# Layer 0 on the Vector engine: a new order for building picks, selecting gathered rows and adding window sums

A Trainium2 kernel in raw Bass, reviewed for correctness before it was run.

## The reference

~~~python
import numpy as np
import jax
import jax.numpy as jnp
def _softmax(x, axis=-1):
    return jax.nn.softmax(x, axis=axis)
def _gelu(x):
    return jax.nn.gelu(x, approximate=True)
def _silu(x):
    return jax.nn.silu(x)
def _sigmoid(x):
    return jax.nn.sigmoid(x)
def _layernorm(x, axis=-1, eps=1e-05):
    m = jnp.mean(x, axis=axis, keepdims=True)
    v = jnp.var(x, axis=axis, keepdims=True)
    return (x - m) / jnp.sqrt(v + eps)
def _scatter_add(tgt, idx, src, axis=0):
    return tgt.at[idx].add(src)
def _segment_sum(src, seg, n):
    return jax.ops.segment_sum(src, seg, n)
kernel_name = 'mk_gnn_preln_d2_gnn_r8_14eea4'
def setup_inputs(seed: int=0):
    np.random.seed(seed)
    _w = jnp.asarray
    def _rec_inputs():
        import jax
        import jax.numpy as jnp
        _gk = jax.random.key(seed)
        x = -0.0005121 + 1.001 * jax.random.normal(jax.random.fold_in(_gk, 1), (12500, 32), jnp.float32)
        src = jax.random.randint(jax.random.fold_in(_gk, 2), (400000,), 0, 12500, jnp.int32)
        dst = jax.random.randint(jax.random.fold_in(_gk, 3), (400000,), 0, 12500, jnp.int32)
        _o = jnp.argsort(dst, stable=True)
        src = src[_o]
        dst = dst[_o]
        edge_attr_32 = 0.000216709 + 1.00012 * jax.random.normal(jax.random.fold_in(_gk, 11), (400000, 32), jnp.float32)
        edge_attr_4 = 0.000714719 + 1.00021 * jax.random.normal(jax.random.fold_in(_gk, 12), (400000, 4), jnp.float32)
        edge_weight = 0.000452788 + 0.999756 * jax.random.normal(jax.random.fold_in(_gk, 14), (400000,), jnp.float32)
        return (x, src, dst, edge_attr_32, edge_attr_4, edge_weight)
    x, src, dst, edge_attr_32, edge_attr_4, edge_weight = _rec_inputs()
    def _L0_gnn_setup():
        import jax, jax.numpy as jnp
        import numpy as np
        N_NODES = 12500
        N_EDGES = 200000
        D_FEAT = 32
        key = jax.random.key(seed)
        k1, k2, k3 = jax.random.split(key, 3)
        x = jax.random.normal(k1, (N_NODES, D_FEAT), dtype=jnp.float32)
        a = jax.random.randint(k2, (2, N_EDGES), 0, N_NODES, dtype=jnp.int64)
        e = jax.random.normal(k3, (N_EDGES,), dtype=jnp.float32)
        return {'x': x, 'a': a, 'e': e}
    _L0_gnn_all = _L0_gnn_setup()
    _L0_gnn_in = {k: v for k, v in _L0_gnn_all.items() if k in ()}
    del _L0_gnn_all
    def _L1_gnn_setup():
        import jax, jax.numpy as jnp
        import numpy as np
        MUL = 8
        N_NODES = 12500
        N_EDGES = 100000
        EDGE_DIM = 32
        MLP_DIM = 64
        W_NUMEL = 4 * MUL * MUL
        ALPHA = 0.25
        C110 = 1.0 / np.sqrt(3.0)
        SI_SCALE = 1.0 / np.sqrt(MUL)
        key = jax.random.key(seed)
        ks = jax.random.split(key, 10)
        node_attr = jax.random.normal(ks[0], (N_NODES, 4 * MUL), dtype=jnp.float32)
        edge_index = jax.random.randint(ks[1], (2, N_EDGES), 0, N_NODES, dtype=jnp.int64)
        edge_sh = jax.random.normal(ks[2], (N_EDGES, 4), dtype=jnp.float32)
        edge_feat = jax.random.normal(ks[3], (N_EDGES, EDGE_DIM), dtype=jnp.float32)
        W1 = jax.random.normal(ks[4], (EDGE_DIM, MLP_DIM), dtype=jnp.float32) / np.sqrt(EDGE_DIM)
        b1 = jnp.zeros((MLP_DIM,), dtype=jnp.float32)
        W2 = jax.random.normal(ks[5], (MLP_DIM, W_NUMEL), dtype=jnp.float32) / np.sqrt(MLP_DIM)
        b2 = jnp.zeros((W_NUMEL,), dtype=jnp.float32)
        si_w0 = jax.random.normal(ks[6], (MUL, MUL), dtype=jnp.float32)
        si_w1 = jax.random.normal(ks[7], (MUL, MUL), dtype=jnp.float32)
        return {'node_attr': node_attr, 'edge_index': edge_index, 'edge_sh': edge_sh, 'edge_feat': edge_feat, 'W1': W1, 'b1': b1, 'W2': W2, 'b2': b2, 'si_w0': si_w0, 'si_w1': si_w1}
    _L1_gnn_all = _L1_gnn_setup()
    _L1_gnn_in = {k: v for k, v in _L1_gnn_all.items() if k in ('W1', 'b1', 'W2', 'b2', 'si_w0', 'si_w1')}
    del _L1_gnn_all
    return {'x': x, 'src': src, 'dst': dst, 'edge_attr_32': edge_attr_32, 'edge_attr_4': edge_attr_4, 'edge_weight': edge_weight, 'L1_gnn_W1': _L1_gnn_in['W1'], 'L1_gnn_b1': _L1_gnn_in['b1'], 'L1_gnn_W2': _L1_gnn_in['W2'], 'L1_gnn_b2': _L1_gnn_in['b2'], 'L1_gnn_si_w0': _L1_gnn_in['si_w0'], 'L1_gnn_si_w1': _L1_gnn_in['si_w1']}
def reference(x, src, dst, edge_attr_32, edge_attr_4, edge_weight, L1_gnn_W1, L1_gnn_b1, L1_gnn_W2, L1_gnn_b2, L1_gnn_si_w0, L1_gnn_si_w1):
    import jax
    import jax.numpy as jnp
    def _L0_gnn_ref(x, a, e):
        import jax, jax.numpy as jnp
        import numpy as np
        N_NODES = 12500
        N_EDGES = 200000
        D_FEAT = 32
        src = a[0]
        tgt = a[1]
        msgs = x[src] * e[:, None]
        out = jax.ops.segment_sum(msgs, tgt, num_segments=x.shape[0])
        return out
    def _L1_gnn_ref(node_attr, edge_index, edge_sh, edge_feat, W1, b1, W2, b2, si_w0, si_w1):
        import jax, jax.numpy as jnp
        import numpy as np
        MUL = 8
        N_NODES = 12500
        N_EDGES = 100000
        EDGE_DIM = 32
        MLP_DIM = 64
        W_NUMEL = 4 * MUL * MUL
        ALPHA = 0.25
        C110 = 1.0 / np.sqrt(3.0)
        SI_SCALE = 1.0 / np.sqrt(MUL)
        n = node_attr.shape[0]
        e = edge_sh.shape[0]
        h = jax.nn.relu(edge_feat @ W1 + b1)
        w = (h @ W2 + b2).reshape(e, 4, MUL, MUL)
        w_000, w_011, w_101, w_110 = (w[:, 0], w[:, 1], w[:, 2], w[:, 3])
        s = node_attr[:, :MUL]
        v = node_attr[:, MUL:].reshape(n, MUL, 3)
        src, dst = (edge_index[0], edge_index[1])
        s_e = s[src]
        v_e = v[src]
        sh0 = edge_sh[:, 0]
        sh1 = edge_sh[:, 1:4]
        m0 = ALPHA * (jnp.einsum('ei,eio->eo', s_e * sh0[:, None], w_000) + C110 * jnp.einsum('eim,em,eio->eo', v_e, sh1, w_110))
        m1 = ALPHA * (jnp.einsum('ei,em,eio->eom', s_e, sh1, w_011) + jnp.einsum('eim,eio->eom', v_e * sh0[:, None, None], w_101))
        out0 = jax.ops.segment_sum(m0, dst, num_segments=n)
        out1 = jax.ops.segment_sum(m1.reshape(e, MUL * 3), dst, num_segments=n).reshape(n, MUL, 3)
        out0 = out0 + SI_SCALE * (s @ si_w0)
        out1 = out1 + SI_SCALE * jnp.einsum('nim,io->nom', v, si_w1)
        return jnp.concatenate([out0, out1.reshape(n, MUL * 3)], axis=-1)
    edge_index = jnp.stack([src, dst])
    h = jnp.maximum(_layernorm(x, axis=-1), 0.0)
    x = x + _L0_gnn_ref(h, edge_index, edge_weight)
    h = jnp.maximum(_layernorm(x, axis=-1), 0.0)
    x = x + _L1_gnn_ref(h, edge_index, edge_attr_4, edge_attr_32, L1_gnn_W1, L1_gnn_b1, L1_gnn_W2, L1_gnn_b2, L1_gnn_si_w0, L1_gnn_si_w1)
    return x
_drawn_inputs = setup_inputs
def setup_inputs(seed=0):
    import zlib
    import numpy as np
    out = dict(_drawn_inputs(seed))
    spreads = {'L1_gnn_b1': (0.0, 0.1), 'L1_gnn_b2': (0.0, 0.1)}
    factors = {}
    for name, (base, spread) in spreads.items():
        noise = np.random.default_rng([zlib.crc32(name.encode()), seed]).standard_normal(out[name].shape)
        drawn = base * np.exp(spread * noise) if base else spread * noise
        out[name] = jnp.asarray(drawn.astype(out[name].dtype))
    for name, factor in factors.items():
        out[name] = (out[name] * factor).astype(out[name].dtype)
    return out
~~~

## The kernel before

This version passed the check below.

Parts that the change does not touch are left out, as marked.

~~~python
from contextlib import ExitStack
import concourse.bass as bass
from concourse import mybir
P = 128
G = 6
SUP = G * P
HALF = SUP // 2
WIN = 32
R0 = 6
R1 = 6
MUL = 8
D = 4 * MUL
HID = 64
BLK = MUL * MUL
WN = 4 * BLK
PC = 5 * MUL
VEC = 2 * MUL
TILE = MUL * PC + 3 * MUL
C110 = 3 ** -0.5
PEG = 3
PERIOD = 3
EXTRA = 2
SLOTS = PERIOD + EXTRA
BATCH = PERIOD
PE1 = R1 - 1
GB = 7
GT = G - 1
PAIR = 2
JG = 4
EPS = 1e-5
# ... lines 31 to 34 left out
ALU = mybir.AluOpType
ACT = mybir.ActivationFunctionType
AX = mybir.AxisListType.X
def largest_divisor(n, most):
    return max(k for k in range(1, most + 1) if n % k == 0)
def gnn_two_layers(nc, x, src_t, src_pe, src_last, dst_flat, dst_t, ew_t, ft_sh, sh_one, w1_2, b1_2, w2_2, si_mat, iota,
                   rows, ident, stacked, b2_2, marks, out):
    N = x.shape[0]
    T = src_t.shape[1]
    S = T // G
    NP = largest_divisor(N, 125)
    J = N // NP
    GR = J // JG
    GU = largest_divisor(GR, 5)
    CH = GR // GU
    SPP = largest_divisor(S, 125)
    SK = S // SPP
    NPE = src_pe.shape[0]
    KP = largest_divisor(NPE, P)
    KK = NPE // KP
    NWIN = -(-N // WIN)
    AW = NWIN * WIN + WIN
    NC = -(-N // (GB * P))
    KD = NC * GB * D
    DIV_BITS, DIV_BY = 10, 147
# ... lines 60 to 63 left out
    def gathered_by_pool(r):
        return GT - 1 if r % PERIOD < EXTRA else GT
    def first_pick(b, r):
        return b * (R0 // PERIOD * SLOTS) + r // PERIOD * SLOTS + 2 * (r % PERIOD)
# ... lines 68 to 75 left out
    def arrivals(b, r):
        return 16 * (G + b * (GT if on_pe(r) else G))
    def before(b, r, ring, k):
        return b + (r - k) // ring, (r - k) % ring
    with ExitStack() as ctx:
        def sb(name, shape, dt=F32):
            return ctx.enter_context(nc.sbuf_tensor(name, shape, dt))
        def psum(name, shape):
            return ctx.enter_context(nc.psum_tensor(name, shape, F32))
        def sem(name):
            return ctx.enter_context(nc.semaphore(name))
        def sems(name, ring):
            return [sem(f"{name}{r}") for r in range(ring)]
        h0_dram = nc.dram_tensor("h0_table", [N, D], F32).ap()
        h1_dram = nc.dram_tensor("h1_table", [N, D], F32).ap()
        base_dram = nc.dram_tensor("base_table", [S], I32).ap()
        key_dram = nc.dram_tensor("key_table", [NPE, 1, P], F32).ap()
        span_dram = nc.dram_tensor("span_table", [S], I32).ap()
# ... lines 94 to 102 left out
        fold_ps = w_ps[:].rearrange("p q k n -> p (q k) n")
        total0_ps = [fold_ps[0:D, PEG + 1, 0:WIN], hp_ps[0:D, 0:WIN]]
        hidden_ps = w_ps[:, 1, 2, 0:HALF]
        iota_ps = sc_ps[:, TILE:TILE + WIN]
# ... lines 107 to 195 left out
        idx_in, ew_in = ([sem(f"{n}{part}") for part in ("first", "rest")] for n in ("idx_in_", "ew_in_"))
        msg0_ready, sum0_ready, acc0_done = sem("msg0_ready"), sem("sum0_ready"), sem("acc0_done")
        keys_in = sems("keys_in", R0 // BATCH)
        table_padded, split_act, split_dve = (sem(n) for n in ("table_padded", "split_act", "split_dve"))
# ... lines 200 to 213 left out
        prod_step, msg1_ready, sum1_ready, sum1_reduced, sum1_folded, acc1_done = (
            sem(n) for n in ("prod_step", "msg1_ready", "sum1_ready", "sum1_reduced", "sum1_folded", "acc1_done"))
        def supertiles(eng, ring, body, lag=0, written_out=0):
            full = S // ring - written_out
            for s in range(ring):
                body(0, s, s)
            with eng.Fori(1, full) as b:
                for r in range(ring):
                    body(b, r, None)
            for s in range(full * ring, S + lag):
                body(s // ring, s % ring, s)
        def groups(eng, body):
# ... lines 226 to 245 left out
        NR = len(in_rows(NP))
# ... lines 247 to 251 left out
        def _(sp):
# ... lines 253 to 290 left out
            def load_keys(b, r, s):
                n, count = b * R0 + r, BATCH if s is None else min(BATCH, S - s)
                if s is None or s >= R0:
                    sp.wait_ge(pick_ready, first_pick(b - 1, r) + SLOTS)
# ... lines 295 to 303 left out
            def load0(b, r, s):
# ... lines 305 to 310 left out
                if s == R0 - 1:
# ... lines 312 to 318 left out
                    sp.dma_start(ew_all[:, rest_cols], ew_t[:, rest_cols]).then_inc(ew_in[1], 16)
            supertiles(sp, R0, load0)
            def wide_loads(layer, loads):
                with if_wide(sp):
# ... lines 323 to 330 left out
            def load1(b, r, s):
                n = b * R1 + r
                if r % 2 == 0:
                    if s is None or s >= R1:
# ... lines 335 to 337 left out
                        sp.nop(nofuse=True)
                    pair = s // 2 if s is not None else b * (R1 // 2) + r // 2
                    sp.dma_start(ft_sh_sb[:, r // 2, :], ft_sh[pair]).then_inc(ft_in[r // 2], 16)
                def load_keys1(first, at, count):
                    sp.dma_start(key1[:, at:at + count, :], key_dram[bass.ds(first + at, count)].rearrange("s a e -> a s e")
                                 .to_broadcast([P, count, P])).then_inc(keys1_in[at // BATCH], 16)
                at, count = (0, BATCH) if r == R1 - 2 else (BATCH, PE1 - BATCH)
                if r >= R1 - 2 and (s is None or s - r + R1 < S):
                    if s == R1 - 2:
# ... lines 347 to 354 left out
                    load_keys1(n - r + R1, at, count)
            supertiles(sp, R1, load1, written_out=1)
            wide_loads(1, [(ft_sh_sb[0:2 * D, 0, 0:HALF], ft_sh[:, :, 0:HALF].rearrange("s (q k) e -> (s q) k e", q=2)),
                           (ft_sh_sb[:, 0, HALF:HALF + G * 4], sh_one)])
# ... lines 359 to 365 left out
        def _(pool):
# ... lines 367 to 384 left out
            pool.memset(table[:, N // P * D:KD], 0.0).then_inc(table_padded, 1)
            supertiles(pool, R0, gathers(R0, h0_dram, idx0_ready, z0_in, sum0_ready, lambda r, s: gathered_by_pool(r)))
            def wide_gathers(layer, rows, loads):
                with if_wide(pool):
# ... lines 389 to 396 left out
            def pool_stages(layer):
                pool.wait_ge((acc0_done, acc1_done)[layer], S)
                with if_wide(pool):
                    pool.wait_ge(wide_free[layer], S + 1)
# ... lines 401 to 410 left out
            def tiles1(r, s):
                return GT if on_pe(r) and (s is None or s >= R1) else G
            supertiles(pool, R1, gathers(R1, h1_dram, idx1_ready, z1_in, msg1_ready, tiles1), written_out=1)
            wide_gathers(1, h1_dram, 3)
            pool_stages(1)
        @block.scalar
        def _(act):
# ... lines 418 to 461 left out
            def weigh(b, r, s):
# ... lines 463 to 475 left out
                if s is None or s + R0 < S:
                    copy_indices(n + R0, r, idx0_ready)
            supertiles(act, R0, weigh, written_out=1)
            act.wait_ge(acc0_done, S)
            with if_wide(act):
                act.wait_ge(wide_free[0], S + 1)
# ... lines 482 to 521 left out
            def edge_rows(b, r, s):
# ... lines 523 to 548 left out
                if s is None or s + 1 < S:
                    prepare(n + 1, *before(b, r, R1, -1), None if s is None else s + 1)
                if s is None or s + R1 < S:
                    copy_indices(n + R1, r, idx1_ready)
                if s == 1:
                    act.wait_ge(table1_in, 16 * (1 + (N % P > 0)))
                    for half in table_halves:
                        nc.scalar.activation(parts_flat[:, 0, half], table[:, half], ACT.Copy).then_inc(split1_act, 1)
            supertiles(act, R1, edge_rows, written_out=1)
            act.wait_ge(acc1_done, S)
            with if_wide(act):
# ... lines 560 to 576 left out
        def _(pe):
            def sum0(b, r, s):
# ... lines 579 to 592 left out
                if s is None or s >= 4:
                    v = (r - 4) % R0
                    pe.wait_ge(msg0_ready, n - 3)
                    if s is None or s >= 6:
                        pe.wait_ge(acc0_done, n - 5)
                    for u in range(G):
                        mm = pe.matmul(total0_ps[v % 2], z[:, v, u, :], onehot[:, v, u, :],
                                       start=(u == 0), stop=(u == G - 1))
                    mm.then_inc(sum0_ready, 1)
            supertiles(pe, R0, sum0, lag=4)
            def wide_sums(layer, before, sums):
                with if_wide(pe):
                    with pe.Fori(0, S) as n:
                        before(n)
                        with pe.Fori(0, NWIN) as w:
                            pe.wait_ge(wide_hot[layer], n * NWIN + w + 1)
                            pe.nop(nofuse=True)
                            sums(n * NWIN + w).then_inc(wide_sum[layer], 1)
            def wide_sums0(turn):
                for u in range(G):
                    mm = pe.matmul(total0_ps[0], z[:, 0, u, :], onehot[:, 0, u, :],
                                   start=(u == 0), stop=(u == G - 1))
                return mm
# ... lines 616 to 633 left out
            def turn(n, k, first, g):
                pe.wait_ge(feat_staged, n + 1)
                if first:
                    pe.wait_ge(added[0], GR)
                else:
                    pe.wait_ge(si_added, n - GU + 1)
                pe.transpose(fold_ps[:, k, 0:NP], feat[0:NP, k], id_sb[0:NP, 0:NP]).then_inc(turned, 1)
# ... lines 641 to 648 left out
            def weight_bank(q, k):
                return w_ps[:, 0, 2, :] if k == 2 else w_ps[:, q, k, :]
            def bias(q, k, rows):
                pe.matmul(weight_bank(q, k), ones_sb[rows, :], b2_rows[rows, :], start=True, stop=False)
# ... lines 653 to 655 left out
            def weights(n, q, turn):
                low, high = halves
                tile_weights(q, 2, turn, halves[turn], 2, False).then_inc(half_ready, 1)
                if turn:
# ... lines 660 to 662 left out
                    tile_weights(q, 1, 1, high, 1, True)
                else:
                    tile_weights(q, 1, 0, high, 0, False)
                    tile_weights(q, 0, 0, low, 0, False)
# ... lines 667 to 682 left out
            def edge_layer(b, r, s):
# ... lines 684 to 690 left out
                if s is None or s < S:
# ... lines 692 to 704 left out
                    weights(n, q, q).then_inc(wts_ready, 1)
                bt, t = before(b, r, R1, -2)
                if on_pe(t) and (s is None or R1 <= s + 2 < S):
                    i = nth(bt, t)
# ... lines 709 to 723 left out
                if s is None or 2 <= s <= S + 1:
# ... lines 725 to 727 left out
                    window_sums(v, v % 3).then_inc(sum1_ready, 1)
            supertiles(pe, R1, edge_layer, lag=3, written_out=1)
            def wide_weights(n):
                pe.wait_ge(wide_in[1], (n + 1) * 48)
# ... lines 732 to 746 left out
        def _(dve):
            def view(t):
                return t[0:NP, 0:J * D].rearrange("p (j d) -> p j d", d=D)
            per = J // CH
            def chunk_columns(t, c):
                return view(t)[:, c * per:(c + 1) * per, :]
            def chunk_stats(t, c):
                return t[:, c * per:(c + 1) * per]
            def centre(of, turn, c, ready, at):
                dve.wait_ge(ready, at)
                nc.vector.tensor_reduce(chunk_stats(st_sum, c), chunk_columns(of, c), AX, ALU.add).then_inc(norm_step[c], 1)
                dve.wait_ge(norm_step[c], turn * 6 + 1)
                nc.vector.tensor_scalar(chunk_stats(st_neg, c), chunk_stats(st_sum, c), -1.0 / D, None, ALU.mult
                                        ).then_inc(norm_step[c], 1)
                dve.wait_ge(norm_step[c], turn * 6 + 2)
                nc.vector.tensor_tensor(chunk_columns(big, c), chunk_columns(of, c),
                                        chunk_stats(st_neg, c).unsqueeze(2).to_broadcast([NP, per, D]),
                                        ALU.add).then_inc(norm_step[c], 1)
                dve.wait_ge(norm_step[c], turn * 6 + 3)
                nc.vector.tensor_tensor(chunk_columns(squares, c), chunk_columns(big, c), chunk_columns(big, c), ALU.mult
                                        ).then_inc(norm_step[c], 1)
                dve.wait_ge(norm_step[c], turn * 6 + 4)
                nc.vector.tensor_reduce(chunk_stats(st_var, c), chunk_columns(squares, c), AX, ALU.add
                                        ).then_inc(norm_step[c], 1)
                dve.wait_ge(norm_step[c], turn * 6 + 5)
                nc.vector.tensor_scalar(chunk_stats(st_eps, c), chunk_stats(st_var, c), 1.0 / D, EPS, ALU.mult, ALU.add
                                        ).then_inc(var_ready, 1)
            def normalise(turn, c):
                dve.wait_ge(std_ready, turn * CH + c + 1)
                nc.vector.reciprocal(chunk_stats(st_inv, c), chunk_stats(st_std, c)).then_inc(norm_step[c], 1)
                dve.wait_ge(norm_step[c], turn * 6 + 6)
                nc.vector.scalar_tensor_tensor(
                    chunk_columns(big, c), chunk_columns(big, c), 0.0,
                    chunk_stats(st_inv, c).unsqueeze(2).to_broadcast([NP, per, D]),
                    ALU.max, ALU.mult).then_inc(h_ready, 1)
            block_bits = P.bit_length() - 1
            def group_number(to, of, steps, first):
                groups_i = to.bitcast(I32)
                nc.vector.tensor_scalar(groups_i, of, block_bits, None, ALU.logical_shift_right).then_inc(steps, 1)
                dve.wait_ge(steps, first + 1)
                nc.vector.tensor_scalar(groups_i, groups_i, DIV_BY, None, ALU.mult).then_inc(steps, 1)
                dve.wait_ge(steps, first + 2)
                nc.vector.tensor_scalar(groups_i, groups_i, DIV_BITS, None, ALU.logical_shift_right).then_inc(steps, 1)
                dve.wait_ge(steps, first + 3)
            for c in range(CH):
                centre(x_sb, 0, c, x_in[c], 16 * NR)
                if c >= 1:
                    normalise(0, c - 1)
            normalise(0, CH - 1)
            dve.wait_ge(part_in, 16 + 16 * len(in_rows(KP)))
            group_number(key_group, key_part, key_cut, 0)
            nc.vector.scalar_tensor_tensor(key_low, key_group, -float(GB * P), key_part, ALU.mult, ALU.add).then_inc(key_cut, 1)
            dve.wait_ge(dst_in, 16 * len(in_rows(SPP)))
            dst_s = dst_sb.rearrange("p (k e) -> p k e", k=SK)
            nc.vector.tensor_reduce(least[:], dst_s, AX, ALU.min).then_inc(reduced, 1)
            nc.vector.tensor_reduce(most[:], dst_s, AX, ALU.max).then_inc(reduced, 1)
            dve.wait_ge(reduced, 2)
            nc.vector.tensor_copy(least_i[:], least[:]).then_inc(table_ready, 1)
            nc.vector.tensor_tensor(span_i[:], most[:], least[:], ALU.subtract).then_inc(table_ready, 1)
            group_number(group_of[:], group_of[:].bitcast(I32), groups_cut, 0)
            nc.vector.tensor_copy(group_of[:], group_of[:].bitcast(I32)).then_inc(groups_cut, 1)
            def split_table(parts_cut, rest_cut):
                for h, half in enumerate(table_halves):
                    dve.wait_ge(parts_cut, h + 1)
                    nc.vector.tensor_tensor(parts_flat[:, 1, half], table[:, half], parts_flat[:, 0, half].bitcast(F32),
                                            ALU.subtract).then_inc(rest_cut, 1)
            split_table(split_act, split_dve)
            def split_bias():
                dve.wait_ge(w2_scaled, 2)
                first, second = b2_rest[:, 0], b2_rest[:, 1]
                nc.vector.tensor_copy(b2_rows[:], b2_sb).then_inc(bias_step, 1)
                dve.wait_ge(bias_step, 1)
                nc.vector.tensor_tensor(first, b2_sb, b2_rows[:], ALU.subtract).then_inc(bias_step, 1)
                dve.wait_ge(bias_step, 2)
                nc.vector.tensor_copy(b2_rows[:], first).then_inc(bias_step, 1)
                dve.wait_ge(bias_step, 3)
                nc.vector.tensor_tensor(second, first, b2_rows[:], ALU.subtract).then_inc(bias_step, 1)
                nc.vector.tensor_scalar(b2_sb, b2_sb, marks_sb[:, 0:1], None, ALU.mult).then_inc(bias_step, 1)
                dve.wait_ge(bias_step, 5)
                nc.vector.scalar_tensor_tensor(first, first, marks_sb[:, 1:2], b2_sb, ALU.mult, ALU.add).then_inc(bias_step, 1)
                dve.wait_ge(bias_step, 6)
                nc.vector.scalar_tensor_tensor(b2_rows[:], second, marks_sb[:, 2:3], first, ALU.mult, ALU.add
                                               ).then_inc(bias_ready, 1)
            def tile_columns(t, n):
                return t[:, bass.ds(n * G, G)]
            def one_hots(n, r, slots):
                return nc.vector.tensor_tensor(
                    onehot[:, r], slots.unsqueeze(1).to_broadcast([P, G, WIN]),
                    tile_columns(rel_sb, n).unsqueeze(2).to_broadcast([P, G, WIN]), ALU.is_equal)
            def first_column(n):
                return dve.value_load(base_row[0:1, bass.ds(n, 1)], min_val=0, max_val=N - 1)
            def take_sums(n, s, base, done, total_ps):
                if s is None or s >= 1:
                    dve.wait_ge(done, n)
                at = acc[:, bass.ds(base, WIN)]
                nc.vector.tensor_tensor(at, at, total_ps, ALU.add).then_inc(done, 1)
            def make_picks(b, r, s):
                whole = s is None or s - r % BATCH + BATCH <= S
                dve.wait_ge(keys_in[r // BATCH], b * 32 + (32 if whole else 16))
                for e in range(picks_of(r)):
                    i, k = first_pick(b, r) + e, (first_pick(0, r) + e) % SLOTS
                    if s is None or s >= PERIOD:
                        dve.wait_ge(picked, i - SLOTS + 1)
                    nc.vector.tensor_tensor(pick[:, k], rows_ps.unsqueeze(2).to_broadcast([P, GB, P]),
                                            key[:, R0 + extra_row(0, r) if e else r].unsqueeze(1).to_broadcast([P, GB, P]),
                                            ALU.is_equal).then_inc(pick_ready, 1)
            def select_group(b, r, e):
                i, k = first_pick(b, r) + e, (first_pick(0, r) + e) % SLOTS
                of = extra_row(b, r) + S if e else b * R0 + r
                done = i * 2
                nc.vector.tensor_tensor(group_hot[:], iota_ps[:, 0:NC], group_of[:, bass.ds(of, 1)].to_broadcast([P, NC]),
                                        ALU.is_equal).then_inc(group_step, 1)
                dve.wait_ge(picked, i + 1)
                dve.wait_ge(group_step, done + 1)
                nc.vector.tensor_tensor(group_prod, fold_ps[:, pick_banks[k], 0:NC * D].rearrange("p (c d) -> p d c", d=D),
                                        group_hot[:].unsqueeze(1).to_broadcast([P, D, NC]), ALU.mult
                                        ).then_inc(group_step, 1)
                dve.wait_ge(group_step, done + 2)
                nc.vector.tensor_reduce(z[:, r, GT - e, :], group_prod, AX, ALU.add
                                        ).then_inc(selected, 1)
            def window_slots():
                dve.wait_ge(dstt_in, 16)
                dve.wait_ge(tab_in, 48)
                nc.vector.tensor_tensor(rel_sb[:].rearrange("p (s g) -> p s g", g=G),
                                        rel_sb[:].bitcast(I32).rearrange("p (s g) -> p s g", g=G),
                                        base_bc[:].unsqueeze(2).to_broadcast([P, S, G]),
                                        ALU.subtract).then_inc(rel_ready, 1)
                dve.wait_ge(rel_ready, 1)
            def widest_span():
                nc.vector.tensor_reduce(span_max[:], span_row, AX, ALU.max).then_inc(span_ready, 1)
            def layer0(b, r, s):
                n = b * R0 + r
                if s == 0:
                    dve.wait_ge(consts_ready, 2)
                    dve.wait_ge(groups_cut, 4)
                if s is None or s < S:
                    make_picks(b, r, s)
                if s is None or 3 <= s <= S + 2:
                    bv, v = before(b, r, R0, 3)
                    if s == 3:
                        window_slots()
                    one_hots(n - 3, v, iota_ps)
                    for e in range(picks_of(v)):
                        select_group(bv, v, e)
                if s is None or s >= 5:
                    if s == 5:
                        dve.wait_ge(cleared, 2)
                    base = first_column(n - 5)
                    dve.wait_ge(sum0_ready, n - 4)
                    take_sums(n - 5, None if s is None else s - 5, base, acc0_done, total0_ps[(r - 5) % 2])
                if s == R0 - 1:
                    widest_span()
                    split_bias()
            supertiles(dve, R0, layer0, lag=5)
            def wide_supertiles(layer, before, last_add, total_ps, between=lambda turn: None):
                free, stepped, hot, summed = wide_free[layer], wide_step[layer], wide_hot[layer], wide_sum[layer]
                added = wide_added[layer]
                with if_wide(dve):
                    dve.wait_ge(last_add, S)
                    dve.nop(nofuse=True)
                    dve.engine_nop().then_inc(free, 1)
                    with dve.Fori(0, S) as n:
                        dve.wait_ge(wide_z[layer], (n + 1) * 16 * G)
                        dve.nop(nofuse=True)
                        before(n)
                        rel = tile_columns(rel_sb, n)
                        nc.vector.tensor_scalar(wide_near[:], rel, float(WIN), float(2 * AW), ALU.is_lt, ALU.mult
                                                ).then_inc(stepped, 1)
                        nc.vector.tensor_tensor(wide_dst[:], rel, base_bc[:, bass.ds(n, 1)].to_broadcast([P, G]),
                                                ALU.add).then_inc(stepped, 1)
                        dve.wait_ge(stepped, n * 3 + 2)
                        nc.vector.tensor_tensor(wide_dst[:], wide_dst[:], wide_near[:], ALU.add).then_inc(stepped, 1)
                        dve.wait_ge(stepped, n * 3 + 3)
                        dve.nop(nofuse=True)
                        with dve.Fori(0, NWIN) as w:
                            turn = n * NWIN + w
                            nc.vector.tensor_tensor(
                                onehot[:, 0], iota_sb[:].unsqueeze(1).to_broadcast([P, G, WIN]),
                                wide_dst[:].unsqueeze(2).to_broadcast([P, G, WIN]), ALU.is_equal).then_inc(hot, 1)
                            between(turn)
                            dve.wait_ge(summed, turn + 1)
                            dve.nop(nofuse=True)
                            nc.vector.tensor_scalar(wide_dst[:], wide_dst[:], float(-WIN), None, ALU.add
                                                    ).then_inc(added, 1)
                            at = acc[:, bass.ds(w * WIN, WIN)]
                            nc.vector.tensor_tensor(at, at, total_ps, ALU.add).then_inc(added, 1)
                            dve.wait_ge(added, turn * 2 + 2)
                            dve.nop(nofuse=True)
                        dve.engine_nop().then_inc(free, 1)
            def wide_messages0(n):
                nc.vector.tensor_tensor(z[:, 0], z[:, 0], tile_columns(ew_all, n).unsqueeze(2).to_broadcast([P, G, D]),
                                        ALU.mult)
            wide_supertiles(0, wide_messages0, acc0_done, total0_ps[0])
            def group_columns(t, n):
                return t[0:NP, bass.ds(n * JG * D, JG * D)]
            def add_folded(layer, to, n, k):
                dve.wait_ge(folded[layer], n + 1)
                nc.vector.tensor_tensor(group_columns(to, n), group_columns(x_sb, n), fold_ps[0:NP, k, 0:JG * D],
                                        ALU.add).then_inc(added[layer], 1)
            for n in range(GR):
                add_folded(0, squares, n, n % GU)
                if n % GU == GU - 1:
                    c = n // GU
                    centre(squares, 1, c, added[0], n + 1)
                    if c >= 1:
                        normalise(1, c - 1)
            normalise(1, CH - 1)
            def add_si(n, k, first, g):
                dve.wait_ge(si_done, n + 1)
                nc.vector.tensor_tensor(group_columns(x_sb, n), group_columns(x_sb, n), fold_ps[0:NP, k, P:P + JG * D],
                                        ALU.add).then_inc(si_added, 1)
            groups(dve, add_si)
            STEPS = 4
            def reduce_sums(k):
                nc.vector.tensor_reduce(reduced_sb[:, k, :, 0], sums_scalar, mybir.AxisListType.XY, ALU.add)
                return nc.vector.tensor_reduce(reduced_sb[:, k, :, 1:4].rearrange("p o m -> p m o"), sums_vector,
                                               AX, ALU.add)
            def products(n, r, q, v, place, select, reduce):
                def step(i):
                    dve.wait_ge(prod_step, n * STEPS + i)
                cf = coef[:, q].rearrange("p g i c -> p (g i) c")
                scalar_out = prod[:, v, :, 0:MUL * VEC].rearrange("p g (i b o) -> p g i b o", i=MUL, b=2)
                vector_out = prod[:, v, :, MUL * VEC:MUL * PC].rearrange("p g (i m o) -> p g i m o", i=MUL, m=3)
                last_out = prod[:, v, :, MUL * PC:TILE].rearrange("p g (m o) -> p g m o", m=3)
                z_g = z[:, r].rearrange("p g (i c) -> p g i c", c=4)
                sh1 = sh_of(r)[:, :, 1:4]
                dve.wait_ge(scalars_ready, n + 1)
                nc.vector.tensor_tensor(vsh[:], z_g[:, :, :, 1:4], sh1.unsqueeze(2).to_broadcast([P, G, MUL, 3]),
                                        ALU.mult).then_inc(prod_step, 1)
                step(1)
                nc.vector.tensor_reduce(cf[:, :, 0], vsh[:].rearrange("p g i m -> p (g i) m"), AX, ALU.add
                                        ).then_inc(prod_step, 1)
                dve.wait_ge(wts_ready, n + 1)
                def scalar_products(wts, tiles):
                    return nc.vector.tensor_tensor(
                        p011[:, tiles], wts[:, :, 2 * MUL:3 * MUL].rearrange("p (g o) i -> p g o i", o=MUL),
                        scalars[:, q, tiles].unsqueeze(2).to_broadcast([P, tiles.stop - tiles.start, MUL, MUL]), ALU.mult)
                def vector_rows(wts, tiles):
                    e = slice(tiles.start * MUL, tiles.stop * MUL)
                    shape = [P, tiles.stop - tiles.start, MUL, 3, MUL]
                    nc.vector.tensor_tensor(
                        vector_out[:, tiles],
                        wts[:, :, 3 * MUL:4 * MUL].rearrange("p (g i) o -> p g i o", i=MUL).unsqueeze(3).to_broadcast(shape),
                        cf[:, e, 2:5].rearrange("p (g i) m -> p g i m", i=MUL).unsqueeze(4).to_broadcast(shape), ALU.mult)
                def scalar_rows(wts, tiles):
                    e = slice(tiles.start * MUL, tiles.stop * MUL)
                    shape = [P, tiles.stop - tiles.start, MUL, 2, MUL]
                    return nc.vector.tensor_tensor(
                        scalar_out[:, tiles],
                        wts[:, :, 0:2 * MUL].rearrange("p (g i) (b o) -> p g i b o", i=MUL, b=2),
                        cf[:, e, 0:2].rearrange("p (g i) b -> p g i b", i=MUL).unsqueeze(4).to_broadcast(shape), ALU.mult)
                first_tiles, last_tiles = slice(0, G - PAIR), slice(G - PAIR, G)
                scalar_products(last_wts_ps, last_tiles)
                dve.wait_ge(coef_ready, n + 1)
                vector_rows(last_wts_ps, last_tiles)
                step(2)
                scalar_rows(last_wts_ps, last_tiles).then_inc(last_wts_used, 1)
                scalar_products(wts_ps[q], first_tiles).then_inc(prod_step, 1)
                vector_rows(wts_ps[q], first_tiles)
                place()
                scalar_rows(wts_ps[q], first_tiles).then_inc(wts_used, 1)
                step(3)
                nc.vector.tensor_reduce(t011[:], p011[:], AX, ALU.add
                                        ).then_inc(prod_step, 1)
                select()
                reduce()
                step(4)
                nc.vector.tensor_tensor(last_out, t011[:].unsqueeze(2).to_broadcast([P, G, 3, MUL]),
                                        sh1.unsqueeze(3).to_broadcast([P, G, 3, MUL]), ALU.mult).then_inc(msg1_ready, 1)
            def make_pick1(b, r, s):
                bt, t = before(b, r, R1, -4)
                i = nth(bt, t)
                dve.wait_ge(keys1_in[t // BATCH], bt * 16)
                if s is None or s + 4 >= 2 * R1:
                    dve.wait_ge(picked1, nth(b, 1) if t == PE1 - 1 else i - PE1 + 1)
                nc.vector.tensor_tensor(pick[:, t], rows_ps.unsqueeze(2).to_broadcast([P, GB, P]),
                                        key1[:, t].unsqueeze(1).to_broadcast([P, GB, P]), ALU.is_equal
                                        ).then_inc(pick1_ready, 1)
            def select_group1(b, r):
                bt, v = before(b, r, R1, -2)
                i = nth(bt, v)
                nc.vector.tensor_tensor(group1_hot[:], iota_sb[:, 0:NC], group_of[:, bass.ds(b * R1 + r + 2, 1)].to_broadcast([P, NC]),
                                        ALU.is_equal).then_inc(group1_step, 1)
                dve.wait_ge(picked1, i + 1)
                dve.wait_ge(group1_step, i * 2 + 1)
                by_group = picked_ps.rearrange("p (c d) -> p d c", d=D)
                nc.vector.tensor_tensor(group1_prod, by_group, group1_hot[:].unsqueeze(1).to_broadcast([P, D, NC]), ALU.mult
                                        ).then_inc(group1_step, 1)
            def sum_groups1(b, r):
                bt, v = before(b, r, R1, -2)
                dve.wait_ge(group1_step, nth(bt, v) * 2 + 2)
                nc.vector.tensor_reduce(z[:, v, GT, :], group1_prod, AX, ALU.add
                                        ).then_inc(selected1, 1)
            def layer1(b, r, s):
                n = b * R1 + r
                q = r % 2
                base = []
                def place():
                    if s is None or s >= 3:
                        base.append(first_column(n - 3))
                selects = on_pe((r + 2) % R1) and (s is None or R1 <= s + 2 < S)
                def select():
                    if selects:
                        select_group1(b, r)
                def reduce():
# ... lines 1052 to 1055 left out
                    if s is None or s >= 3:
                        take_sums(n - 3, None if s is None else s - 3, base[0], acc1_done, total1_ps)
                    if on_pe((r + 4) % R1) and (s is None or R1 <= s + 4 < S):
                        make_pick1(b, r, s)
# ... lines 1060 to 1065 left out
                if s is None or s < S:
                    products(n, r, q, r % 3, place, select, reduce)
                else:
                    place()
                    reduce()
            supertiles(dve, R1, layer1, lag=3, written_out=1)
            def wide_messages1(n):
                dve.wait_ge(wide_in[1], (n + 1) * 48)
# ... lines 1074 to 1080 left out
def kernel(**inputs):
# ... lines 1082 to 1085 left out
    N, E = a["x"].shape[0], a["src"].shape[0]
    S = -(-E // (SUP * R1)) * R1
    spare = S * SUP - E
    def padded(t, last=False):
        more = np.broadcast_to(t[-1:], (spare, *t.shape[1:])) if last else np.zeros((spare, *t.shape[1:]), t.dtype)
        return np.concatenate([t, more])
    src, dst = padded(a["src"], True), padded(a["dst"], True)
# ... lines 1093 to 1101 left out
    w2_2 = np.tile(by_input(a["L1_gnn_W2"]), (2, 1))
    b2_2 = np.tile(by_input(a["L1_gnn_b2"]), (P, 2))
# ... lines 1104 to 1110 left out
    stacked = np.tile(alpha * np.eye(WIN, dtype=np.float32), (P // WIN, 1))
# ... lines 1112 to 1121 left out
    arrays = {
# ... lines 1123 to 1131 left out
        "iota": np.tile(np.arange(WIN, dtype=np.float32), (P, 1)),
# ... lines 1133 to 1138 left out
    for name, v in arrays.items():
        v = np.ascontiguousarray(v)
        sent[f"in_{name}"] = v
        args.append(nc.dram_tensor(f"in_{name}", v.shape, mybir.dt.from_np(v.dtype), kind="ExternalInput").ap())
    args.append(nc.dram_tensor("out_0", (N, D), F32, kind="ExternalOutput").ap())
# ... lines 1144 to 1147 left out
~~~

## The change

The Vector engine's layer-0 stage builds the picks of supertile n+1 in step n, so the Tensor engine finds its pick operands ready one step earlier. The addition of window sums to `acc` moves one supertile later, from n-5 to n-6. By then the Tensor engine has normally finished that sum, and the Vector engine should not stall on `sum0_ready`. The lag of the loop grows from 5 to 6 so that the last sums are still taken.

~~~diff
--- before.py
+++ after.py
@@ -878,27 +878,29 @@
                 n = b * R0 + r
                 if s == 0:
                     dve.wait_ge(consts_ready, 2)
                     dve.wait_ge(groups_cut, 4)
-                if s is None or s < S:
+                if s == 0:
                     make_picks(b, r, s)
                 if s is None or 3 <= s <= S + 2:
                     bv, v = before(b, r, R0, 3)
                     if s == 3:
                         window_slots()
                     one_hots(n - 3, v, iota_ps)
                     for e in range(picks_of(v)):
                         select_group(bv, v, e)
-                if s is None or s >= 5:
-                    if s == 5:
+                if s is None or s + 1 < S:
+                    make_picks(*before(b, r, R0, -1), None if s is None else s + 1)
+                if s is None or s >= 6:
+                    if s == 6:
                         dve.wait_ge(cleared, 2)
-                    base = first_column(n - 5)
-                    dve.wait_ge(sum0_ready, n - 4)
-                    take_sums(n - 5, None if s is None else s - 5, base, acc0_done, total0_ps[(r - 5) % 2])
+                    base = first_column(n - 6)
+                    dve.wait_ge(sum0_ready, n - 5)
+                    take_sums(n - 6, None if s is None else s - 6, base, acc0_done, total0_ps[r % 2])
                 if s == R0 - 1:
                     widest_span()
                     split_bias()
-            supertiles(dve, R0, layer0, lag=5)
+            supertiles(dve, R0, layer0, lag=6)
             def wide_supertiles(layer, before, last_add, total_ps, between=lambda turn: None):
                 free, stepped, hot, summed = wide_free[layer], wide_step[layer], wide_hot[layer], wide_sum[layer]
                 added = wide_added[layer]
                 with if_wide(dve):
~~~

## The check

The check is the build for the chip, then a run in the instruction-level simulator with its race detector on. The run must end, and the outputs must be finite and agree with the reference within bounds. The ways it can end:

A. it passes
B. a data race: two accesses to the same memory (SBUF, PSUM or DRAM) that nothing orders, a PSUM bank conflict among them
C. a semaphore race: a wait that different increments can meet, or an increment or clear that is not ordered with a wait and can change what the wait sees
D. deadlock or hang: instructions wait on each other for ever, whether the build finds the cycle, the simulator stops, or the run times out
E. NaN or inf turns up in an output or on the way
F. wrong values: finite, but they differ from the reference by more than the check allows
G. a read of memory that was never written or still holds another tile's data, or an access out of bounds
H. the build refuses the kernel: no space, an operand or instruction that the hardware rules do not allow, or a check of the builder such as low-precision accumulation
I. the chip stops the program with an error

## The review, before the run

**Sizes.** E = 400000 and SUP = 768, so S = ceil(400000/4608)·6 = 522. With R0 = 6 and `written_out` left at 0, `full = S // ring - written_out` is 87. Steps 0..5 are written out with a number. `eng.Fori(1, full)` runs b = 1..86 with `s` None, which is n = 6..521. The tail is s = 522..527.

**Pick lookahead at the loop's end (least trust).** The new line is `if s is None or s + 1 < S: make_picks(*before(b, r, R0, -1), ...)`. Inside the Fori the guard is always true, so trip b = 86, r = 5 (n = 521) also builds picks. `before(86, 5, 6, -1)` gives b = 87, r = 0, which is supertile 522 and does not exist.

That call takes `whole` as true because `s` is None. It executes `dve.wait_ge(keys_in[r // BATCH], b * 32 + 32)`, which is `keys_in[0] >= 87*32 + 32 = 2816`. The keys come from `supertiles(sp, R0, load0)`, which has no lag and covers supertiles 0..521. By the existing wait convention each whole batch contributes 32, so `keys_in[0]` gets 87 batches and stops at 2784. The old loop's last wait on it, at b = 86, was exactly 2784.

Nothing visible can supply the missing 32. The body of `load_keys` is partly hidden, but its count `min(BATCH, S - s)` and the unlagged loop leave no batch at 522. The other loops that look ahead, such as `supertiles(act, R0, weigh, written_out=1)` with `s + R0 < S`, write out the last ring for this reason. This loop does not.

The Vector engine would stop before `take_sums(515)`. The PE would stop at its wait on `acc0_done`, and the Pool stages that need `acc0_done >= S` would never start.

**`cleared`.** The guard became `if s == 6: dve.wait_ge(cleared, 2)`. No body call has s = 6, since numbered calls are 0..5 and 522 onward, so this wait is never emitted. The first `take_sums(0)` at n = 6 then has no direct order against the clearing of `acc`.

The clearing code is not shown. If it is a Pool memset ahead of the `table_padded` memset, there is a chain through `table_padded`, the ScalarE split and `dve.wait_ge(parts_cut, h + 1)`. Completion in program order on Pool would then order it. If it sits elsewhere, this may be a data race that shows earlier than the stall.

**Sum banks.** PE sums n-4 into `total0_ps[v % 2]` after `acc0_done >= n-5`, so item n-6 has been taken. The new `take_sums(n - 6, ...)` reads `total0_ps[r % 2]`. R0 is even, so the parity agrees, and `sum0_ready >= n-5` is the right count.

**Steady-state waits.** DVE step n needs PE's picks n-3 and n-2 and PE's sum n-6. PE's sum n-4 needs take n-6 from DVE step n. With PE doing pick n in step n (partly hidden), no cycle closes.

**`pick` slots.** `make_picks(n+1)` waits `picked >= i - SLOTS + 1`, which frees the slot of item n-2. At s = 2 the passed value 3 correctly turns that wait on.

**`onehot` and `z` rings.** At step n the slot of n-9 is overwritten. Step n-1 waited for the sum of n-7, so PE has finished with it. Safe.

**Key reuse.** SP reloads after `pick_ready >= first_pick(b-1, r) + SLOTS`; making picks earlier only brings this forward.

**Tail of the sums.** s = 522..527 takes items 516..521, so lag 6 is the right count.

**Shapes, dtypes, numerics.** These operands are unchanged, and `acc` is added in the same order.

Chances: A 2%, B 10%, C 2%, D 82%, E 1%, F 1%, G 1%, H 1%, I 0%.

Forecast: D

## The result

The version deadlocked.

~~~text
DeadlockException: Deadlock detected!
simulate(): machine quiescent with 41 timeline(s) still parked — deadlock:
  core 0 I-1818: parked on SemWait { wait: SyncWait { sync_type: semaphore, id: 177, ant_name: Some("selected"), wait_mode: sem_ge_imm, wait_value: Some(867), wait_reg: None }, receive_overhead_ns: 8 }
  core 0 I-1819: parked on DeviceAcquire { device: Engine { engine: Activation, component: WAIT_STAGE }, role: OTHER, parts: DeviceParts { mask: 65535, mode: 0 } }
  core 0 I-1821: parked on DeviceAcquire { device: Engine { engine: Activation, component: WAIT_STAGE }, role: OTHER, parts: DeviceParts { mask: 65535, mode: 0 } }
  core 0 I-1822: parked on DeviceAcquire { device: Engine { engine: Activation, component: WAIT_STAGE }, role: OTHER, parts: DeviceParts { mask: 65535, mode: 0 } }
  core 0 I-1823: parked on DeviceAcquire { device: Engine { engine: Activation, component: WAIT_STAGE }, role: OTHER, parts: DeviceParts { mask: 65535, mode: 0 } }
  core 0 I-1824: parked on DeviceAcquire { device: Engine { engine: Activation, component: WAIT_STAGE }, role: OTHER, parts: DeviceParts { mask: 65535, mode: 0 } }
  core 0 I-1826: parked on DeviceAcquire { device: Engine { engine: Activation, component: WAIT_STAGE }, role: OTHER, parts: DeviceParts { mask: 65535, mode: 0 } }
  core 0 I-1827: parked on DeviceAcquire { device: Engine { engine: Activation, component: WAIT_STAGE }, role: OTHER, parts: DeviceParts { mask: 65535, mode: 0 } }
  core 0 I-1829: parked on DeviceAcquire { device: Engine { engine: Activation, component: WAIT_STAGE }, role: OTHER, parts: DeviceParts { mask: 65535, mode: 0 } }
  core 0 I-1833: parked on DeviceAcquire { device: Engine { engine: Activation, component: ISSUE_QUEUE }, role: OTHER, parts: DeviceParts { mask: 65535, mode: 0 } }
  core 0 I-185: parked on SemWait { wait: SyncWait { sync_type: semaphore, id: 131, ant_name: Some("h_ready"), wait_mode: sem_ge_imm, wait_value: Some(6), wait_reg: None }, receive_overhead_ns: 0 }
  core 0 I-3386: parked on DeviceAcquire { device: Engine { engine: PE, component: WAIT_STAGE }, role: OTHER, parts: DeviceParts { mask: 65535, mode: 0 } }
  core 0 I-3386: parked on SemWait { wait: SyncWait { sync_type: semaphore, id: 166, ant_name: Some("acc0_done"), wait_mode: sem_ge_reg, wait_value: None, wait_reg: Some("PE_tmp_3180") }, receive_overhead_ns: 29 }
  core 0 I-3387: parked on DeviceAcquire { device: Engine { engine: PE, component: WAIT_STAGE }, role: OTHER, parts: DeviceParts { mask: 65535, mode
~~~

## The repair

A later version passed the same check. Against the failing version:

~~~diff
--- before.py
+++ after.py
@@ -893,19 +893,19 @@
                 if s is None or s >= 6:
                     if s == 6:
                         dve.wait_ge(cleared, 2)
                     base = first_column(n - 6)
                     dve.wait_ge(sum0_ready, n - 5)
                     take_sums(n - 6, None if s is None else s - 6, base, acc0_done, total0_ps[r % 2])
                 if s == R0 - 1:
                     widest_span()
                     split_bias()
-            supertiles(dve, R0, layer0, lag=6)
+            supertiles(dve, R0, layer0, lag=6, written_out=1)
             def wide_supertiles(layer, before, last_add, total_ps, between=lambda turn: None):
                 free, stepped, hot, summed = wide_free[layer], wide_step[layer], wide_hot[layer], wide_sum[layer]
                 added = wide_added[layer]
                 with if_wide(dve):
                     dve.wait_ge(last_add, S)
                     dve.nop(nofuse=True)
                     dve.engine_nop().then_inc(free, 1)
                     with dve.Fori(0, S) as n:
                         dve.wait_ge(wide_z[layer], (n + 1) * 16 * G)
~~~

## Why

**The fault.** Two lines combine to cause it:

- `if s is None or s + 1 < S:` in front of `make_picks(*before(b, r, R0, -1), ...)`. In a Fori trip `s` is None, so this guard is always true.
- `supertiles(dve, R0, layer0, lag=6)`, which leaves `written_out` at 0.

S is 522, so `full = S // ring - written_out` is 87 and `eng.Fori(1, full)` runs b = 1..86, which is n = 6..521. Trip b = 86, r = 5 is n = 521, the last supertile. It calls `make_picks` for (87, 0), which is supertile 522, and 522 does not exist.

**The unmet wait.** That call first runs `dve.wait_ge(keys_in[r // BATCH], b * 32 + (32 if whole else 16))`. With b = 87 and `whole` true, it wants `keys_in[0]` at 2816. The key loads run under `supertiles(sp, R0, load0)`, which has no lag and covers supertiles 0..521. By the 32 per batch in the wait, 87 batches reach 87·32 = 2784. The missing 32 have no producer. This is a wait that nothing can meet, rather than a ring of waits.

**How the message follows.** In step 521 the Vector engine's code order is: `select_group` for 518, `make_picks` for 522, `take_sums` for 515.

- The first row, which by its place among the ScalarE rows is ScalarE's, waits for `selected` at 867. `first_pick(86, 3)` is 865 and `first_pick(86, 4)` is 867, so 867 is the count through supertile 519. Supertile 519 is selected in Vector step 522, after the stuck call. Selects through 518 give only 865.
- PE waits on `acc0_done` with a register value, so it is inside its own Fori and n is at most 521. `take_sums(514)` in Vector step 520 made the count 515. The wait `n - 5` is first unmet at n = 521, where it needs 516. That increment belongs to `take_sums(515)`, which stands after the stuck call.
- `sum0_ready` cannot be the blocker at step 521. It needs 516, and PE step 519, which sums 515, had passed.
- The `h_ready` wait for 6 needs the second normalisation, later still in the Vector code. The ScalarE rows on `WAIT_STAGE` or `ISSUE_QUEUE` are queued behind the first one.

**The repair.** `written_out=1` on the Vector loop is its only line. `full` becomes 86, the Fori covers n = 6..515, and steps 516..527 carry a number. At s = 521 the guard `s + 1 < S` is false, so no call is made for 522. At n = 515 the call is for 516, whose keys exist. The unmet wait is removed and no real order is lost, so this is a cure.

The new lag, the `s >= 6` bounds and `total0_ps[r % 2]` are untouched by the repair. So is `if s == 6: dve.wait_ge(cleared, 2)`. No body call has s equal to 6 in either version, so that wait is never emitted, and the repaired version passed without it.

**Not settled.** The printed list is cut off before any row that names the Vector engine, so the `keys_in` wait is reached by elimination and count. Parts of `load_keys` and `load0` are left out. Which engine holds I-185, and why I-3386 is listed twice, is not shown.

## On a chip

The chip would hang too: the code waits for a semaphore value that no instruction produces, whatever the timing. The Trainium skill's page "Debugging Trainium Hangs" names unsatisfiable semaphore waits as a usual cause of kernel-level hangs, and such a run ends when the execute times out. This was not run on a chip.

## The review in hindsight

The review was right in both letter and place. The deciding step was to evaluate the new guard at the last Fori trip, n = 521, where `s` is None. It followed `before(86, 5, 6, -1)` to (87, 0) and set 2816 wanted against 2784 delivered. It also compared this loop with `supertiles(act, R0, weigh, written_out=1)`, and the repair makes the same addition.

Its prediction that the Vector engine stops before `take_sums(515)` and PE on `acc0_done` agrees with the printed rows.

The `cleared` doubt was correctly seen as a wait that is never emitted. The run with the repair, which still lacks it, reported no race, so the race detector found the clearing of `acc` ordered in some other way; the code that clears it is not shown.

## What to carry to other kernels

When a loop body gains work for item n+1, evaluate its guard at the last trip of the rolled loop, where a compile-time step number is absent and a test such as `s is None or s + 1 < S` cannot stop it. Take the last ring of steps out of the rolled loop and write those steps out with numbers, so that none is dropped and the guard can act, and count the producer's total increments against the largest wait. In the same pass, check that each one-off test such as `s == 6` names a step that is really written out, since otherwise its wait is never emitted.
